# A change to a kernel

A Trainium2 kernel in raw Bass. Each change is traced through the code before it is run; then its result is given, and at the end why.

## The inputs

From the reference program:

~~~python
kernel_name = 'mk_vit_tower_cls_d1_tok_img256_r4_bac19c'
~~~

The reference program's inputs, by name, type and shape:

~~~text
x: float32 [8, 64, 128, 64]
cls_tok: float32 [1, 1, 64]
L0_tok_W: float32 [64, 1152]
L0_attn_WQ: float32 [64, 64]
L0_attn_WK: float32 [64, 64]
L0_attn_WV: float32 [64, 64]
L0_ffn_Wr: float32 [64, 8]
L0_ffn_br: float32 [8]
L0_ffn_W1: float32 [8, 64, 64]
L0_ffn_b1: float32 [8, 64]
L0_ffn_g1: float32 [8, 64]
L0_ffn_be1: float32 [8, 64]
L0_ffn_m1: float32 [8, 64]
L0_ffn_v1: float32 [8, 64]
L0_ffn_W2: float32 [8, 64, 64]
L0_ffn_b2: float32 [8, 64]
L0_ffn_g2: float32 [8, 64]
L0_ffn_be2: float32 [8, 64]
L0_ffn_m2: float32 [8, 64]
L0_ffn_v2: float32 [8, 64]
L0_ffn_Wo: float32 [8, 64, 64]
L0_ffn_bo: float32 [8, 64]
~~~

## The kernel

This version passes the check below. Parts that the changes do not touch are left out, as marked.

~~~python
from contextlib import ExitStack
import numpy as np
import concourse.bass as bass
from concourse import mybir
F32 = mybir.dt.float32
F32R = mybir.dt.float32r
ALU = mybir.AluOpType
ACT = mybir.ActivationFunctionType
AX = mybir.AxisListType.X
NB, C, T, V = 8, 64, 128, 64
D = 64
NTOK = 16
PATCH = 16
STEP = 8
S = V * NTOK
NT = S // 128
# ... lines 17 to 19 left out
NEXP, NPAIR = 8, 4
CH = 512
QG = 4
SCALE = 1.0 / np.sqrt(D)
# ... lines 24 to 26 left out
def dft_table():
# ... lines 28 to 36 left out
    for half in range(2):
        for r in range(4):
            out[64 * half:64 * half + 64, r] = flat[4 * half + r]
# ... lines 40 to 43 left out
def tower(nc, x, cls_tok, tok_W, WQ, WK, WV, Wr, br, W1, b1, g1, be1, m1, v1,
          W2, b2, g2, be2, m2, v2, Wo, bo, ident_in, dft_in, out):
    ctx = ExitStack()
    def sb(name, shape, dt=F32):
        return ctx.enter_context(nc.sbuf_tensor(name, shape, dt))
    def pb(name, shape, dt=F32):
        return ctx.enter_context(nc.psum_tensor(name, shape, dt))
    def sem(name):
        return ctx.enter_context(nc.semaphore(name))
# ... lines 53 to 59 stand in the diff
        xc = sb("xc", [128, NT, D])
        e32 = [sb(f"e32_{i}", [128, NT, D]) for i in range(2)]
        prod = sb("prod", [128, NT, 2, D])
        xc2 = sb("xc2", [128, NT, D])
# ... lines 64 to 66 left out
        eT = [sb(f"eT{i}", [128, S], F32R) for i in range(2)]
        Gh = sb("Gh", [128, S], F32R)
        Gl = sb("Gl", [128, S], F32R)
        EP = sb("EP", [128, 3, S])
        PT = [sb(f"PT{g}", [128, 4 * (g + 1), CH]) for g in range(2)]
        UT = sb("UT", [128, CH])
        half_m = UT
        pv = sb("pv", [128, QG, D])
        ot = sb("ot", [128, QG, D])
        E2T = sb("E2T", [128, NB, CH])
        h1 = sb("h1", [128, 2, NPAIR, CH])
        t2b = sb("t2b", [128, NPAIR, CH])
        ident = sb("ident", [128, 128])
# ... lines 80 to 89 left out
        c0B = sb("c0B", [128, D])
        c1B = sb("c1B", [128, D])
        e0T = sb("e0T", [64, 128])
        ag = sb("ag", [128, 2, D])
# ... lines 94 to 103 stand in the diff
        bn = sb("bn", [128, 5, 2, NPAIR])
        bnr = sb("bnr", [10 * NPAIR, 128])
        bn_s = sb("bn_s", [128, 2, NPAIR])
        bn_c = sb("bn_c", [128, 2, NPAIR])
        s1, c1 = bn_s[:, 0, :], bn_c[:, 0, :]
        onesf = sb("onesf", [128, 128])
# ... lines 110 to 117 left out
        pz = sb("pz", [128, 5, QG])
        cst = sb("cst", [128, 16])
        gl9 = sb("gl9", [128, 9, NEXP])
        gw9 = sb("gw9", [128, 9, NEXP])
        gs9 = sb("gs9", [128, 3, 9])
        f64 = sb("f64", [64, 128])
        clsS = sb("clsS", [8, 16])
        h2c = sb("h2c", [8, D])
        ccx = sb("ccx", [8, D])
# ... lines 127 to 137 stand in the diff
        WTo = EPs[:, 2560:2560 + 512].rearrange("p (d g) -> p d g", d=D)
        prE = prod[:, :, :, :].rearrange("p a b c -> p (a b c)")[:, 0:640].rearrange("p (d g) -> p d g", d=D)
        prO = Z[:, 0:512].rearrange("p (d g) -> p d g", d=D)
        sumE = e232[:, 0:5, :]
        sumO = xc2[:, 0:5, :]
# ... lines 143 to 153 stand in the diff
        M0 = pb("M0", [128, CH])
        M1 = pb("M1", [128, CH])
        L1p = [[Sp[i][:, CH * c:CH * c + CH] for c in range(2)] for i in range(2)]
        L2p = [PTp[0], PTp[1]]
        ld_first, ld_w, ld_x, ld_ffn, ld_bn, st_cls = (
            sem(n) for n in "ld_first ld_w ld_x ld_ffn ld_bn st_cls".split())
        wt_copied, evn_mul, evn_sum, odd_mul, odd_sum = (
            sem(n) for n in "wt_copied evn_mul evn_sum odd_mul odd_sum".split())
        y_ready, z_done, zt_ready, h_done = (
            sem(n) for n in "y_ready z_done zt_ready h_done".split())
        n1_sum, n1_mean, n1_cent, n1_sq, n1_ss, n1_var, n1_rstd = (
            sem(n) for n in "n1_sum n1_mean n1_cent n1_sq n1_ss n1_var n1_rstd".split())
        e_done, eh_done, el_done, prod_done, sr_done, r0_done = (
            sem(n) for n in "e_done eh_done el_done prod_done sr_done r0_done".split())
        et_ready, et_done, g_ready, gh_done, gl_done = (
            sem(n) for n in "et_ready et_done g_ready gh_done gl_done".split())
        s_ready, max_done, negm_done, exp_done, tri_done, p_done, pt_ready, pt_done = (
            sem(n) for n in "s_ready max_done negm_done exp_done tri_done p_done pt_ready pt_done".split())
        u_ready, u_done, o_ready, p0_arg, p0_exp, p0_done, tot_done, rinv_done = (
            sem(n) for n in "u_ready u_done o_ready p0_arg p0_exp p0_done tot_done rinv_done".split())
        a0_done, ot_done, pv_done, pvs_done, h2_done = (
            sem(n) for n in "a0_done ot_done pv_done pvs_done h2_done".split())
        n2_sum, n2_mean, n2_cent, n2_sq, n2_ss, n2_var, n2_rstd = (
            sem(n) for n in "n2_sum n2_mean n2_cent n2_sq n2_ss n2_var n2_rstd".split())
        e2_done, feat_done, e2t_ready, e2t_done = (
            sem(n) for n in "e2_done feat_done e2t_ready e2t_done".split())
        passed_pool, passed_dve = (
            sem(n) for n in "passed_pool passed_dve".split())
        l1_ready, h1_done, l2_ready, t_done = (
            sem(n) for n in "l1_ready h1_done l2_ready t_done".split())
        l3_ready, y_done, tr_ready, oa_done, o_done, hw_done = (
# ... lines 185 to 202 stand in the diff
            engine, = (steps for steps in once.values() if step in steps)
            return [0, *(place + 1 for place, name in enumerate(engine) if name == step)][max(n, 0)]
        def at(value):
            return max(value, 0) if isinstance(value, int) else value
        def bc(ap, n):
            return ap.unsqueeze(2).to_broadcast([ap.shape[0], ap.shape[1], n])
        def bct(ap, n):
            return ap.unsqueeze(1).to_broadcast([ap.shape[0], n, ap.shape[1]])
        def Hb(b, t0=0, n=NT):
            return H[:, bass.ds(b, 1), t0 * D:(t0 + n) * D].rearrange("p a (t d) -> p (a t) d", d=D)
        def chunks(t):
            if t < QG:
                return [(t, 0, t + 1)]
            return [(QG + 2 * (t - QG), 0, QG), (QG + 2 * (t - QG) + 1, QG, t - QG + 1)]
        NCH = 12
        block = ctx.enter_context(nc.Block())
        @block.sync
        def _(sp):
            sp.dma_start(Wraw, tok_W.rearrange("d (g c) -> d g c", c=C)).then_inc(ld_first, 16)
            sp.dma_start(dft[:, :, :], dft_in.rearrange("p (r g) -> p r g", r=5)).then_inc(ld_first, 16)
            sp.dma_start(ident[:, :], ident_in).then_inc(ld_first, 16)
            for n, src in enumerate((WQ, WK, WV)):
                sp.dma_start(qkv[:, n, :], src).then_inc(ld_w, 16)
            sp.dma_start(c0B[:, :], cls_tok[0, :, :].to_broadcast([128, D])).then_inc(ld_w, 16)
            for n, src in enumerate((g1, g2, v1, v2, b1, b2, m1, m2, be1, be2)):
                sp.dma_start(bnr[NPAIR * n:NPAIR * n + NPAIR, :], src.rearrange("(a s) k -> a (s k)", s=2)).then_inc(ld_bn, 16)
            def load_x(b):
                sp.wait_ge(y_ready, at(b))
                for half in range(2):
                    src = x[bass.ds(b, 1), :, :, :].rearrange("a c (j h r) v -> (a c) j h (r v)", h=2, r=4)
                    sp.dma_start(X[64 * half:64 * half + 64, :, :, :].rearrange("p j r v -> p j (r v)"),
                                 src[:, :, half, :]).then_inc(ld_x, 16)
            load_x(0)
# ... lines 236 to 248 stand in the diff
            with sp.Fori(1, NB) as b:
                load_x(b)
            def store(k, b, c):
                sp.wait_ge(o_done, at(k + 2))
                dst = out[bass.ds(b, 1), 1 + CH * c:1 + CH * (c + 1), :].rearrange("a (t p) d -> p (a t) d", p=128)
                sp.dma_start(dst, O32[c][:, :, :]).then_inc(st_half[c], 16)
            sp.wait_ge(o_done, 1)
            sp.dma_start(out[:, 0, :], Oc[:, :]).then_inc(st_cls, 16)
            with sp.Fori(0, NB) as b:
                store(2 * b, b, 0)
                store(2 * b + 1, b, 1)
            sp.wait_ge(st_half[0], at(16 * NB))
            sp.wait_ge(st_half[1], at(16 * NB))
            sp.wait_ge(st_cls, 16)
        @block.gpsimd
        def _(pool):
# ... lines 265 to 271 stand in the diff
            pool.wait_ge(ld_first, 48)
            pool.wait_ge(wt_copied, 3)
            for r in range(5):
                pool.wait_ge(odd_sum, at(r))
                pool.tensor_tensor(prO, WTo, bct(dft[:, r, 2 * EVEN:NRI], D), ALU.mult).then_inc(odd_mul, 1)
            pool.wait_ge(dve_steps, nth("c_ss", 1))
            pool.tensor_scalar(st[:, 2, 0:1], st[:, 1, 0:1], 1.0 / D, EPS_LN, ALU.mult, ALU.add).then_inc(pool_steps, 1)
            pool.wait_ge(pool_steps, nth("c_var", 1))
            pool.wait_ge(pool_steps, nth("const_set", 1))
            pool.tensor_tensor(st[:, 3, 0:1], st[:, 2, 0:1], half_m[:, 0:1], ALU.pow).then_inc(pool_steps, 1)
            pool.wait_ge(act_steps, nth("bn_Tc", 1))
            pool.tensor_scalar(bn[:, 1, :, :], bn[:, 1, :, :], 1.0, EPS_BN, ALU.mult, ALU.add).then_inc(pool_steps, 1)
            pool.tensor_tensor(bn[:, 2, :, :], bn[:, 2, :, :], bn[:, 3, :, :], ALU.subtract).then_inc(pool_steps, 1)
            pool.wait_ge(pool_steps, nth("bn_var", 1))
            pool.tensor_tensor(bn[:, 1, :, :], bn[:, 1, :, :], half_m[:, 0:2 * NPAIR].rearrange("p (l a) -> p l a", l=2),
                               ALU.pow).then_inc(pool_steps, 1)
            pool.wait_ge(pool_steps, nth("bn_rstd", 1))
            pool.tensor_tensor(bn_s[:, :, :], bn[:, 1, :, :], bn[:, 0, :, :], ALU.mult).then_inc(pool_steps, 1)
            pool.wait_ge(pool_steps, nth("bn_scale", 1))
            pool.tensor_tensor(bn[:, 2, :, :], bn[:, 2, :, :], bn_s[:, :, :], ALU.mult).then_inc(pool_steps, 1)
# ... lines 292 to 306 stand in the diff
                pool.wait_ge(n1_ss, at(b + 1))
                pool.sem_inc(passed_pool)
                pool.tensor_scalar(st[:, 2, :], st[:, 1, :], 1.0 / D, EPS_LN, ALU.mult, ALU.add).then_inc(n1_var, 1)
# ... lines 310 to 317 left out
            def ln1_prod(b, q):
# ... lines 319 to 323 left out
                pool.tensor_tensor(prod[:, :, :, :],
                                   e32[q][:, :, :].unsqueeze(2).to_broadcast([128, NT, 2, D]),
                                   ag[:, :, :].unsqueeze(1).to_broadcast([128, NT, 2, D]),
                                   ALU.mult).then_inc(prod_done, 1)
# ... lines 328 to 333 left out
            def add_rest(b, g):
                pool.wait_ge(a0_done, at(2 * b + g + 1))
                pool.sem_inc(passed_pool)
                pool.tensor_tensor(pv[:, :, :], bc(pz[:, 4, :], D), bct(v0B[:, :], QG), ALU.mult).then_inc(pv_done, 1)
# ... lines 338 to 340 left out
                pool.tensor_tensor(hb, hb, pv[:, :, :], ALU.add).then_inc(pvs_done, 1)
# ... lines 342 to 345 left out
                pool.tensor_tensor(hb, hb, ot[:, :, :], ALU.add).then_inc(h2_done, 1)
            def ln2_rstd(b):
                pool.wait_ge(n2_ss, at(b + 1))
                pool.sem_inc(passed_pool)
                pool.tensor_scalar(st2[:, 2, :], st2[:, 1, :], 1.0 / D, EPS_LN, ALU.mult, ALU.add).then_inc(n2_var, 1)
# ... lines 351 to 414 left out
        def _(act):
            def copy(dst, src):
                return act.activation(dst, src, ACT.Copy)
# ... lines 418 to 442 left out
            def z_copy(b):
                act.wait_ge(y_ready, at(b + 1))
                act.wait_ge(zt_ready, at(b))
                copy(Zv, M0[:, :].rearrange("p (n v) -> p v n", n=NTOK)).then_inc(z_done, 1)
# ... lines 447 to 450 left out
            def ln1_sq(b, q):
                act.wait_ge(n1_cent, at(b + 1))
                act.wait_ge(u_ready, at(2 * (b - 1)))
                act.activation(e32[q][:, :, :], xc[:, :, :], ACT.Square).then_inc(n1_sq, 1)
            def ln1_high(b, q):
                act.wait_ge(e_done, at(b + 1))
                act.wait_ge(et_ready, at(2 * b))
                copy(ehl[:, :, 0:D], e32[q][:, :, :]).then_inc(eh_done, 1)
            def et_copy(b, q, c):
                act.wait_ge(et_ready, at(2 * b + c + 1))
                copy(eT[q][:, CH * c:CH * c + CH], M0[:, :]).then_inc(et_done, 1)
            def gh(b, c):
                act.wait_ge(g_ready, at(2 * b + c + 1))
                act.wait_ge(s_ready, at(8 * (b - 1) + 4 * c + 4))
                copy(Gh[:, CH * c:CH * c + CH], M0[:, :]).then_inc(gh_done, 1)
            def expo(b, q, t):
# ... lines 467 to 469 left out
                act.activation(EP[:, t % 2, 0:n], Sp[t % 2][:, 0:n], ACT.Exp, bias=negm[q][:, t:t + 1],
                               scale=SCALE).then_inc(exp_done, 1)
            def pt_copy(b, t):
                for i, k0, n in chunks(t):
# ... lines 474 to 477 left out
                    copy(PT[g][:, k0:k0 + n, 128 * tq:128 * tq + 128],
                         PTp[i % 2][:, 0:128 * n].rearrange("p (k q) -> p k q", q=128)).then_inc(pt_done, 1)
            def u_copy(b, g):
                act.wait_ge(u_ready, at(2 * b + g + 1))
                act.wait_ge(o_ready, at(2 * b + g))
                copy(UT[:, :], M1[:, :]).then_inc(u_done, 1)
# ... lines 484 to 486 left out
            def ln2_sq(b):
# ... lines 488 to 490 left out
                act.activation(e232[:, :, :], xc2[:, :, :], ACT.Square).then_inc(n2_sq, 1)
            def e2t_copy(b):
                act.wait_ge(e2t_ready, at(b + 1))
# ... lines 494 to 502 stand in the diff
            gh(0, 0)
            gh(0, 1)
            expo(0, 0, 0)
# ... lines 506 to 555 left out
            copy(e2cT[:, :], M1[0:64, 0:8]).then_inc(act_steps, 1)
            for c in range(2):
                act.wait_ge(pe_steps, nth("q_fT", c + 1))
                act.activation(FT[:, CH * c:CH * c + CH], Sp[0][0:64, CH * c:CH * c + CH], ACT.Copy, scale=1.0 / NB)\
                    .then_inc(act_steps, 1)
            act.wait_ge(pe_steps, nth("q_cm", 1))
            copy(f64[:, :], Sp[1][0:64, CH:CH + 128]).then_inc(act_steps, 1)
            act.wait_ge(dve_steps, nth("q_sub", 1))
            act.activation(gl9[:, :, :], gl9[:, :, :], ACT.Exp).then_inc(act_steps, 1)
            for c in range(3):
                act.wait_ge(pe_steps, nth("q_wT", c + 1))
                n = QG if c < 2 else 1
# ... lines 568 to 586 stand in the diff
                               scale=s1[:, p:p + 1]).then_inc(act_steps, 1)
# ... lines 588 to 594 stand in the diff
            h1_next(0)
            y_copy(0, 0)
            y_copy(0, 1)
# ... lines 598 to 605 left out
        @block.vector
        def _(dve):
            dve.wait_ge(ld_first, 48)
            dve.tensor_copy(identR[:, :], ident[:, :]).then_inc(dve_steps, 1)
# ... lines 610 to 612 left out
            dve.tensor_scalar(st[:, 0, 0:1], st[:, 0, 0:1], -1.0 / D, None, ALU.mult).then_inc(dve_steps, 1)
            dve.wait_ge(dve_steps, nth("c_mean", 1))
            dve.tensor_scalar(c1B[:, :], c0B[:, :], st[:, 0, 0:1], None, ALU.add).then_inc(dve_steps, 1)
            dve.wait_ge(wt_copied, 2)
            for r in range(5):
                dve.wait_ge(evn_sum, at(r))
                dve.tensor_tensor(prE, WTe, bct(dft[:, r, 0:2 * EVEN], D), ALU.mult).then_inc(evn_mul, 1)
# ... lines 620 to 625 left out
            dve.tensor_tensor(Wef[:, :, 0, :], sumE, sumO, ALU.add).then_inc(dve_steps, 1)
# ... lines 627 to 632 left out
            dve.wait_ge(pool_steps, nth("c_rstd", 1))
            dve.tensor_scalar(e0B[:, :], c1B[:, :], st[:, 3, 0:1], None, ALU.mult).then_inc(dve_steps, 1)
            dve.wait_ge(act_steps, nth("c_vecc", 2))
            dve.wait_ge(dve_steps, nth("c_e0", 1))
# ... lines 637 to 644 stand in the diff
                dve.reduce_sum(st[:, 0, :], Hb(b), AX).then_inc(n1_sum, 1)
                dve.wait_ge(n1_sum, at(b + 1))
                dve.tensor_scalar(st[:, 0, :], st[:, 0, :], -1.0 / D, None, ALU.mult).then_inc(n1_mean, 1)
                dve.wait_ge(n1_mean, at(b + 1))
                dve.tensor_tensor(xc[:, :, :], Hb(b), bc(st[:, 0, :], D), ALU.add).then_inc(n1_cent, 1)
# ... lines 650 to 652 left out
            def ln1_e(b, q):
                dve.wait_ge(n1_rstd, at(b + 1))
                dve.tensor_tensor(e32[q][:, :, :], xc[:, :, :], bc(st[:, 3, :], D), ALU.mult).then_inc(e_done, 1)
# ... lines 656 to 664 left out
            def smax(b, q, t):
                dve.wait_ge(s_ready, at(8 * b + t + 1))
                dve.reduce_max(rmax[:, t:t + 1], Sp[t % 2][:, :], AX).then_inc(max_done, 1)
                dve.wait_ge(max_done, at(8 * b + t + 1))
                dve.tensor_scalar(negm[q][:, t:t + 1], rmax[:, t:t + 1], sr[q][:, t, 0:1], -SCALE,
                                  ALU.max, ALU.mult).then_inc(negm_done, 1)
# ... lines 671 to 677 left out
            def class_arg(b, q, g):
                ts = slice(QG * g, QG * g + QG)
                dve.wait_ge(pv_done, at(2 * b + g))
                dve.scalar_tensor_tensor(out=pz[:, 0, :], in0=sr[q][:, ts, 0], scalar=SCALE, in1=negm[q][:, ts],
                                         op0=ALU.mult, op1=ALU.add).then_inc(p0_arg, 1)
            def p0_rest(b, q, g):
                ts = slice(QG * g, QG * g + QG)
                dve.wait_ge(p0_exp, at(2 * b + g + 1))
                dve.scalar_tensor_tensor(out=pz[:, 2, :], in0=sr[q][:, ts, 0], scalar=0.0, in1=pz[:, 1, :],
                                         op0=ALU.not_equal, op1=ALU.mult).then_inc(p0_done, 1)
                dve.wait_ge(p0_done, at(2 * b + g + 1))
                dve.wait_ge(p_done, at(8 * b + 4 * g + 4))
                dve.scalar_tensor_tensor(out=pz[:, 3, :], in0=rsum[q][:, ts], scalar=EPS_SUM, in1=pz[:, 2, :],
                                         op0=ALU.add, op1=ALU.add).then_inc(tot_done, 1)
# ... lines 692 to 694 left out
                dve.tensor_tensor(pz[:, 4, :], pz[:, 2, :], pz[:, 3, :], ALU.mult).then_inc(a0_done, 1)
            def o_norm(b, g):
                dve.wait_ge(o_ready, at(2 * b + g + 1))
                dve.wait_ge(h2_done, at(2 * b + g))
                dve.tensor_tensor(ot[:, :, :], M1[:, 0:QG * D].rearrange("p (t d) -> p t d", d=D), bc(pz[:, 3, :], D),
                                  ALU.mult).then_inc(ot_done, 1)
            def ln2_centre(b):
# ... lines 702 to 705 left out
                dve.tensor_scalar(st2[:, 0, :], st2[:, 0, :], -1.0 / D, None, ALU.mult).then_inc(n2_mean, 1)
                dve.wait_ge(n2_mean, at(b + 1))
                dve.tensor_tensor(xc2[:, :, :], Hb(b), bc(st2[:, 0, :], D), ALU.add).then_inc(n2_cent, 1)
# ... lines 709 to 711 left out
            def ln2_e(b):
                dve.wait_ge(n2_rstd, at(b + 1))
                dve.tensor_tensor(e2tok, xc2[:, :, :].rearrange("p (c i) d -> p c i d", c=2),
                                  st2[:, 3, :].rearrange("p (c i) -> p c i", c=2).unsqueeze(3).to_broadcast([128, 2, QG, D]),
                                  ALU.mult).then_inc(e2_done, 1)
            ln1_centre(0)
            ln1_ss(0, 0)
            ln1_e(0, 0)
            ln1_sr(0, 0)
# ... lines 721 to 726 stand in the diff
                        smax(b, q, t + 1)
                    elif not last:
                        smax(b + 1, 1 - q, 0)
# ... lines 730 to 770 left out
            dve.reduce_max(clsS[:, 0:1], PTp[0][0:8, 0:128], AX).then_inc(dve_steps, 1)
            dve.wait_ge(dve_steps, nth("k_max", 1))
            dve.tensor_scalar(clsS[:, 1:2], clsS[:, 0:1], w00[0:8, 0:1], -SCALE, ALU.max, ALU.mult).then_inc(dve_steps, 1)
            dve.wait_ge(dve_steps, nth("k_max2", 1))
            dve.scalar_tensor_tensor(out=clsS[:, 2:3], in0=w00[0:8, 0:1], scalar=SCALE, in1=clsS[:, 1:2],
                                     op0=ALU.mult, op1=ALU.add).then_inc(dve_steps, 1)
            dve.wait_ge(act_steps, nth("k_exp", 1))
            dve.scalar_tensor_tensor(out=clsS[:, 4:5], in0=w00[0:8, 0:1], scalar=0.0, in1=clsS[:, 3:4],
                                     op0=ALU.not_equal, op1=ALU.mult).then_inc(dve_steps, 1)
            dve.wait_ge(dve_steps, nth("k_p0", 1))
            dve.tensor_scalar(clsS[:, 5:6], clsS[:, 4:5], EPS_SUM, None, ALU.add).then_inc(dve_steps, 1)
# ... lines 782 to 784 left out
            dve.tensor_tensor(clsS[:, 6:7], clsS[:, 4:5], clsS[:, 5:6], ALU.mult).then_inc(dve_steps, 1)
# ... lines 786 to 789 left out
            dve.reduce_sum(clsS[:, 7:8], h2c[:, :], AX).then_inc(dve_steps, 1)
            dve.wait_ge(dve_steps, nth("k_sum", 1))
            dve.tensor_scalar(clsS[:, 8:9], clsS[:, 7:8], -1.0 / D, None, ALU.mult).then_inc(dve_steps, 1)
            dve.wait_ge(dve_steps, nth("k_mean", 1))
            dve.tensor_scalar(ccx[:, :], h2c[:, :], clsS[:, 8:9], None, ALU.add).then_inc(dve_steps, 1)
            dve.wait_ge(act_steps, nth("k_sq", 1))
            dve.reduce_sum(clsS[:, 9:10], e2c[:, :], AX).then_inc(dve_steps, 1)
            dve.wait_ge(pool_steps, nth("k_rstd", 1))
            dve.tensor_scalar(e2c[:, :], ccx[:, :], clsS[:, 11:12], None, ALU.mult).then_inc(dve_steps, 1)
            dve.wait_ge(pe_steps, nth("q_lg", 1))
            dve.tensor_tensor(gl9[:, :, :], Sp[1][:, 0:72].rearrange("p (t e) -> p t e", e=NEXP), bct(brB[:, :], 9),
                              ALU.add).then_inc(dve_steps, 1)
            dve.wait_ge(dve_steps, nth("q_lgb", 1))
            dve.reduce_max(gs9[:, 0, :], gl9[:, :, :], AX).then_inc(dve_steps, 1)
            dve.wait_ge(dve_steps, nth("q_mx", 1))
            dve.tensor_tensor(gl9[:, :, :], gl9[:, :, :], bc(gs9[:, 0, :], NEXP), ALU.subtract).then_inc(dve_steps, 1)
            dve.wait_ge(act_steps, nth("q_exp", 1))
            dve.reduce_sum(gs9[:, 1, :], gl9[:, :, :], AX).then_inc(dve_steps, 1)
            dve.wait_ge(dve_steps, nth("q_sum", 1))
            dve.reciprocal(gs9[:, 2, :], gs9[:, 1, :]).then_inc(dve_steps, 1)
            dve.wait_ge(dve_steps, nth("q_rc", 1))
# ... lines 811 to 867 stand in the diff
        def _(pe):
            ON = dict(start=True, stop=True)
            pe.wait_ge(ld_first, 48)
            order = [NF * i + g for i in range(2) for g in range(0, NF, 2)] + [NF * i + g for i in range(2) for g in range(1, NF, 2)]
            for n, gidx in enumerate(order):
                bank, c0 = (Sp[0], D * n) if n < 5 else (Sp[0], CH + D * (n - 5)) if n < 10 else (Sp[1], D * (n - 10))
                for row in (0, 64):
                    ins = pe.matmul(bank[row:row + 64, c0:c0 + D], Wraw[:, gidx, :], ident[0:64, 0:64], **ON)
# ... lines 876 to 879 left out
            pe.transpose(M1[:, 320:360], bnr[:, :], ident[0:40, 0:40]).then_inc(pe_steps, 1)
            pe.matmul(M1[0:64, D:2 * D], qkv[:, 1, :], qkv[:, 0, :], **ON)
            for row in (0, 64):
                pe.matmul(M1[row:row + 64, 0:D], qkv[:, 0, :], qkv[:, 1, :], **ON)
                ins = pe.matmul(M1[row:row + 64, 2 * D:3 * D], qkv[:, 2, :], ident[0:64, 0:64], **ON)
# ... lines 885 to 929 left out
            def score(b, q, t):
                pe.wait_ge(gl_done, at(2 * b + 1 + t // QG))
                pe.wait_ge(p_done, at(8 * b + t - 1))
                for w_, first_ in ((Gh, True), (Gl, False)):
                    for n in range(1 if 2 <= t <= 5 else 2):
                        ins = pe.matmul(Sp[t % 2][:, CH * n:CH * n + CH], w_[:, 128 * t:128 * t + 128],
                                        eT[q][:, CH * n:CH * n + CH], start=first_, stop=not first_,
                                        skip_group_check=True)
# ... lines 938 to 946 left out
            def u_group(b, q, g):
                pe.wait_ge(pt_done, at(NCH * b + (NCH if g else QG)))
                pe.wait_ge(ot_done, at(2 * b + g))
                nk = QG * (g + 1)
                for k in range(nk):
                    q0 = 128 * max(0, k - QG * g)
                    half = slice(D * (k % 2), D * (k % 2) + D)
# ... lines 954 to 956 left out
            def o_group(b, g):
                pe.wait_ge(u_done, at(2 * b + g + 1))
                for i in range(QG):
                    rows = slice(0, D if g == 0 and i == 0 else 128)
                    ins = pe.matmul(M1[:, D * i:D * i + D], UT[rows, 128 * i:128 * i + 128], WVT[rows, :], **ON)
                ins.then_inc(o_ready, 1)
            def e2_turn(b):
                pe.wait_ge(e2_done, at(b + 1))
                for i in range(QG):
                    ins = pe.transpose(M1[:, 128 * i:128 * i + 128], e232[:, 2 * i:2 * i + 2, :], ident[:, :])
# ... lines 967 to 972 left out
            pe.transpose(M1[0:64, 3 * D:3 * D + 128], e0B[:, :], ident[:, :]).then_inc(pe_steps, 1)
            pe.wait_ge(act_steps, nth("c_e0Tc", 1))
            pe.matmul(M1[:, 0:D], e0T[:, :], AT32[:, :], **ON)
            pe.matmul(M1[:, D:2 * D], e0T[:, :], A32[0:64, :], **ON)
            pe.matmul(M1[:, 2 * D:3 * D], e0T[:, :], WVT[0:64, :], **ON).then_inc(pe_steps, 1)
            y_part(0, 2)
# ... lines 979 to 989 stand in the diff
            e_turn(0, 0, 1)
            pe.wait_ge(dve_steps, nth("al_done", 2))
            g_half(0, 0, 0)
            g_half(0, 0, 1)
            pe.wait_ge(act_steps, nth("c_vecc", 2))
# ... lines 995 to 1000 stand in the diff
                        score_right(b, q, t + 3)
                    if t < NT - 2:
                        score(b, q, t + 2)
# ... lines 1004 to 1054 left out
            pe.transpose(PTp[0][0:8, 0:128], r0max[:, :], ident[:, :]).then_inc(pe_steps, 1)
# ... lines 1056 to 1066 left out
            pe.transpose(M1[0:64, 0:8], e2c[:, :], ident[0:8, 0:8]).then_inc(pe_steps, 1)
            pe.matmul(Sp[1][0:64, CH:CH + 128], e2c[:, :], cst[0:8, 0:1].to_broadcast([8, 128]), **ON).then_inc(pe_steps, 1)
            pe.wait_ge(act_steps, nth("q_fc", 2))
            for t in range(NT):
                pe.matmul(Sp[1][:, NEXP * t:NEXP * t + NEXP], FT[:, 128 * t:128 * t + 128], Wr_s[:, :], **ON)
            pe.wait_ge(act_steps, nth("q_cmc", 1))
            pe.matmul(Sp[1][:, NEXP * NT:NEXP * NT + NEXP], f64[:, :], Wr_s[:, :], **ON).then_inc(pe_steps, 1)
            pe.wait_ge(dve_steps, nth("q_w", 1))
            pe.wait_ge(dve_steps, nth("k_max", 1))
            for c in range(3):
                if c == 2:
                    pe.wait_ge(act_steps, nth("q_wTc", 1))
                for i in range(QG if c < 2 else 1):
                    ins = pe.transpose(PTp[c % 2][0:8, 128 * i:128 * i + 128], gw9[:, QG * c + i, :], ident[:, :])
# ... lines 1081 to 1101 stand in the diff
                    rows = slice(64 * c, 64 * c + 64)
# ... lines 1103 to 1126 stand in the diff
            ins.then_inc(pe_steps, 1)
            layer1(0, 0)
# ... lines 1129 to 1176 stand in the diff
        'L0_ffn_b1', 'L0_ffn_g1', 'L0_ffn_be1', 'L0_ffn_m1', 'L0_ffn_v1', 'L0_ffn_W2', 'L0_ffn_b2', 'L0_ffn_g2',
        'L0_ffn_be2', 'L0_ffn_m2', 'L0_ffn_v2', 'L0_ffn_Wo', 'L0_ffn_bo']
_OUTS = [((NB, S + 1, D), 'float32')]
def kernel(**inputs):
# ... lines 1181 to 1192 left out
    for i, (shape, dtype) in enumerate(_OUTS):
# ... lines 1194 to 1199 left out
~~~

## The check

Each version is built for the chip and then run in the instruction-level simulator with its race detector on. The run must end, and the outputs must be finite and agree with the reference within bounds. A version can fail by a data race, a semaphore race, a deadlock, NaN or inf, wrong values, a read of memory that it has not written, or a refusal by the build. The simulator fills memory that was never written with NaN and refuses most reads of bytes that still belong to an earlier tile.

## Change 1, to the kernel above

~~~diff
--- before.py
+++ after.py
@@ -53,7 +53,7 @@
     with ctx:
         XW = sb("XW", [128, NPAIR * (S + 128)])
         X = XW[:, 0:4096].rearrange("p (j r v) -> p j r v", j=16, r=4)
-        WB = XW[:, :].rearrange("p (e s) -> p e s", e=NPAIR)
+        WB = XW[:, 0:4096].rearrange("p (e s) -> p e s", e=NEXP)
         Z = sb("Z", [128, S])
         Zv = Z[:, 0:CH].rearrange("p (v n) -> p v n", n=NTOK)
         H = sb("H", [128, NB, NT * D])
@@ -94,10 +94,10 @@
         v0B = sb("v0B", [128, D])
         w00 = sb("w00", [128, 1])
         W1f = sb("W1f", [128, NEXP * D])
-        W2f = sb("W2f", [128, NPAIR, 128])
-        Wof = sb("Wof", [128, NPAIR, D])
-        c2sel = sb("c2sel", [128, NPAIR * NEXP])
-        negc2 = sb("negc2", [128, NPAIR])
+        W2f = sb("W2f", [128, NPAIR, D])
+        Wof = sb("Wof", [128, NEXP, D])
+        c2sel = sb("c2sel", [64, NEXP * NEXP])
+        negc2 = sb("negc2", [128, NEXP])
         Wr_s = sb("Wr_s", [64, NEXP])
         bo_s = sb("bo_s", [NEXP, D])
         brB = sb("brB", [128, NEXP])
@@ -127,11 +127,11 @@
         e2c = sb("e2c", [8, D])
         e2cT = sb("e2cT", [64, 8])
         h1c = sb("h1c", [128, NPAIR, 8])
-        t2c = sb("t2c", [128, NPAIR, 8])
-        yTc = sb("yTc", [128, 8])
+        t2c = sb("t2c", [64, NEXP, 8])
+        yTc = sb("yTc", [64, 8])
         Oc = sb("Oc", [8, D])
         Hs = H[:, 2:8, :].rearrange("p b n -> p (b n)")
-        dgs, s2B = (Hs[:, CH * i:CH * (i + 1)] for i in range(2))
+        dgs, s2B = Hs[:, 0:CH], Hs[:, CH:CH + NPAIR * D]
         EPs = EP[:, :, :].rearrange("p a n -> p (a n)")
         Wraw = EPs[0:64, 768:768 + NRI * C].rearrange("p (g c) -> p g c", c=C)
         WTe = EPs[:, 1920:1920 + 640].rearrange("p (d g) -> p d g", d=D)
@@ -143,11 +143,10 @@
         FT = Z[0:64, :]
         wT = EPs[0:NEXP, 0:9 * 128]
         gx = [EPs[:, 1152:2176].rearrange("p (t n) -> p t n", t=NT), prod[:, :, :, :].rearrange("p t s d -> p t (s d)")]
-        gx8 = xc2[:, :, :].rearrange("p t d -> p (t d)").rearrange("p (a n) -> p a n", a=NPAIR)
         e2tok = e232[:, :, :].rearrange("p (i c) d -> p c i d", c=2)
         ftok = feat[:, :, :].rearrange("p (c i) d -> p c i d", c=2)
         O32 = [xc[:, QG * i:QG * i + QG, :] for i in range(2)]
-        t2 = [EPs[:, 0:2048].rearrange("p (a n) -> p a n", a=NPAIR), t2b]
+        t2 = [(EPs[:, CH * e:CH * e + CH] if e < 4 else t2b[:, e - 4, :]) for e in range(NEXP)]
         yT = [UT, Z[:, 0:CH]]
         Sp = [pb(f"Sp{i}", [128, 2 * CH]) for i in range(2)]
         PTp = [pb(f"PTp{i}", [128, CH]) for i in range(2)]
@@ -185,18 +184,18 @@
             sem(n) for n in "l3_ready y_done tr_ready oa_done o_done hw_done".split())
         st_half = [sem(f"st_half{c}") for c in range(2)]
         once = {
-            "pool_steps": """const_set const_set const_set bn_z const_set c_var c_rstd bn_var bn_m bn_rstd bn_scale bn_ms bn_shift
-                bn_neg bn_c2z bn_c2 bn_c2 bn_diag bn_w2
+            "pool_steps": """const_set const_set const_set const_set c_var c_rstd bn_var bn_m bn_rstd bn_scale bn_ms bn_shift
+                bn_c2z bn_diag bn_w2
                 k_h1 k_h2 k_var k_rstd""".split(),
             "act_steps": """a_copied a_copied a_copied bn_Tc ah_done ah_done c_sq c_e0Tc c_vecc c_vecc
-                bn_row
-                k_exp k_sq k_eTc q_fc q_fc q_cmc q_exp q_wTc q_wTc q_wTc q_bcc q_bcc q_bcc q_bcc q_bcc
+                bn_row bn_neg bn_neg bn_c2 bn_c2
+                k_exp k_sq k_eTc q_fc q_fc q_cmc q_exp q_wTc q_wTc q_wTc q_bcc q_bcc q_bcc q_bcc
                 c_h1 c_h1 c_h1 c_h1 c_y""".split(),
             "dve_steps": """tabR c_sum c_mean c_cent wef_done wef_done al_done al_done c_ss c_e0 c_w00p c_w00 bn_bo
                 k_max k_max2 k_neg k_p0 k_tot k_rc k_a0 k_sum k_mean k_cent k_ss k_e2
-                q_lgb q_mx q_sub q_sum q_rc q_w q_gx q_gx q_gx q_gx q_gx q_wbc c_t""".split(),
+                q_lgb q_mx q_sub q_sum q_rc q_w q_gx q_gx q_gx q_gx q_wbc c_t""".split(),
             "pe_steps": """wraw_T wraw_T wraw_T bn_T a_ready c_e0T c_vec bn_rows bn_c2wo k_r0T q_fT q_fT k_eT q_cm q_lg
-                q_wT q_wT q_wT q_bc q_bc q_bc q_bc q_bc q_wb c_l1 c_l2 c_l3 c_tr""".split(),
+                q_wT q_wT q_wT q_bc q_bc q_bc q_bc q_wb c_l1 c_l2 c_l3 c_tr""".split(),
         }
         pool_steps, act_steps, dve_steps, pe_steps = (sem(engine) for engine in once)
         def nth(step, n):
@@ -236,13 +235,11 @@
             for half in range(2):
                 sp.dma_start(W1f[64 * half:64 * half + 64, :].rearrange("p (e h) -> p e h", e=NEXP),
                                W1.rearrange("e d h -> d e h")).then_inc(ld_ffn, 16)
-            sp.wait_ge(pool_steps, nth("bn_z", 1))
             for half in range(2):
-                sp.dma_start(W2f[64 * half:64 * half + 64, :, 64 * half:64 * half + 64],
+                sp.dma_start(W2f[64 * half:64 * half + 64, :, :],
                                W2.rearrange("(a s) h k -> s h a k", s=2)[half, :, :, :]).then_inc(ld_ffn, 16)
             for half in range(2):
-                sp.dma_start(Wof[64 * half:64 * half + 64, :, :],
-                               Wo.rearrange("(a s) h k -> s h a k", s=2)[half, :, :, :]).then_inc(ld_ffn, 16)
+                sp.dma_start(Wof[64 * half:64 * half + 64, :, :], Wo.rearrange("e h k -> h e k")).then_inc(ld_ffn, 16)
             sp.dma_start(Wr_s[:, :], Wr).then_inc(ld_ffn, 16)
             sp.dma_start(bo_s[:, :], bo).then_inc(ld_ffn, 16)
             sp.dma_start(brB[:, :], br.rearrange("(a e) -> a e", a=1).to_broadcast([128, NEXP])).then_inc(ld_ffn, 16)
@@ -265,7 +262,6 @@
             pool.memset(half_m[:, :], -0.5).then_inc(pool_steps, 1)
             pool.memset(onesf[:, :], 1.0).then_inc(pool_steps, 1)
             pool.memset(cst[:, :], 1.0 / NB).then_inc(pool_steps, 1)
-            pool.memset(W2f[:, :, :], 0.0).then_inc(pool_steps, 1)
             pool.wait_ge(pool_steps, nth("const_set", 3))
             pool.memset(cst[:, 8:16], -0.5).then_inc(pool_steps, 1)
             pool.memset(feat[:, :, :], 0.0).then_inc(feat_done, 1)
@@ -292,15 +288,8 @@
             pool.wait_ge(pool_steps, nth("bn_ms", 1))
             pool.tensor_tensor(bn_c[:, :, :], bn[:, 2, :, :], bn[:, 4, :, :], ALU.add).then_inc(pool_steps, 1)
             pool.wait_ge(pool_steps, nth("bn_shift", 1))
-            pool.tensor_scalar(negc2[:, :], bn_c[:, 1, :], -1.0, 0.0, ALU.mult, ALU.add).then_inc(pool_steps, 1)
             pool.memset(c2sel[:, :], 0.0).then_inc(pool_steps, 1)
             pool.wait_ge(pool_steps, nth("bn_c2z", 1))
-            for s in range(2):
-                rows = slice(64 * s, 64 * s + 64)
-                pool.wait_ge(pool_steps, nth("bn_c2", s))
-                pool.tensor_scalar(c2sel[rows, s:NPAIR * NEXP:NEXP + 2], bn_c[rows, 1, :], 1.0, 0.0,
-                                   ALU.mult, ALU.add).then_inc(pool_steps, 1)
-            pool.wait_ge(pool_steps, nth("bn_c2", 2))
             pool.tensor_tensor(dgs.rearrange("p (a n) -> p a n", a=NPAIR), bct(ident[:, :], NPAIR), bc(bn_s[:, 1, :], 128),
                                ALU.mult).then_inc(pool_steps, 1)
             def ln1_rstd(b):
@@ -494,9 +483,14 @@
                 copy(E2T[:, bass.ds(b, 1), :], M1[:, :].unsqueeze(1)).then_inc(e2t_done, 1)
             z_copy(0)
             h_copy(0)
+            ln1_sq(0, 0)
             act.wait_ge(pe_steps, nth("bn_rows", 1))
-            copy(s2B, PTp[0][:, :]).then_inc(act_steps, 1)
-            ln1_sq(0, 0)
+            copy(s2B, PTp[0][:, 0:NPAIR * D]).then_inc(act_steps, 1)
+            act.wait_ge(pool_steps, nth("bn_c2z", 1))
+            for s, c2 in enumerate((PTp[0][:, 256:260], PTp[1][:, 256:260])):
+                act.activation(negc2[:, s:NEXP:2], c2, ACT.Copy, scale=-1.0).then_inc(act_steps, 1)
+            for s, c2 in enumerate((PTp[0][0:64, 256:260], PTp[1][0:64, 256:260])):
+                copy(c2sel[:, (NEXP + 1) * s::2 * (NEXP + 1)], c2).then_inc(act_steps, 1)
             ln1_high(0, 0)
             et_copy(0, 0, 0)
             et_copy(0, 0, 1)
@@ -568,19 +562,17 @@
                 copy(wT[:, CH * c:CH * c + 128 * n], PTp[c % 2][0:8, 0:128 * n]).then_inc(act_steps, 1)
             for i in range(NPAIR):
                 act.wait_ge(pe_steps, nth("q_bc", i + 1))
-                copy(WB[:, i, 0:S], Sp[i % 2][:, :]).then_inc(act_steps, 1)
-            act.wait_ge(pe_steps, nth("q_bc", NPAIR + 1))
-            copy(WB[:, :, S:S + 128], M0[:, :].rearrange("p (e s) -> p e s", e=NPAIR)).then_inc(act_steps, 1)
+                copy(WB[:, 2 * i:2 * i + 2, :], Sp[i % 2][:, :].rearrange("p (e s) -> p e s", e=2)).then_inc(act_steps, 1)
             def h1_pair(b, p):
                 for c in range(2):
                     act.wait_ge(l1_ready, at(8 * b + 2 * p + c + 1))
-                    act.wait_ge(l2_ready, at(8 * b + 2 * p + c - 7))
+                    act.wait_ge(l2_ready, at(8 * b + 2 * p - 6))
                     act.activation(h1[:, c, p, :], L1p[p % 2][c], ACT.Relu, bias=c1[:, p:p + 1],
                                    scale=s1[:, p:p + 1]).then_inc(h1_done, 1)
             def y_copy(b, c):
-                act.wait_ge(l3_ready, at(2 * b + c + 1))
+                act.wait_ge(l3_ready, at(4 * b + 4))
                 act.wait_ge(tr_ready, at(2 * b + c - 1))
-                copy(yT[c][:, :], M0[:, :]).then_inc(y_done, 1)
+                copy(yT[c][:, :], (M0, M1)[c][:, :]).then_inc(y_done, 1)
             act.wait_ge(pe_steps, nth("c_l1", 1))
             for p in range(NPAIR):
                 act.activation(h1c[:, p, :], M1[:, 8 * p:8 * p + 8], ACT.Relu, bias=c1[:, p:p + 1],
@@ -588,7 +580,7 @@
             for p in range(NPAIR):
                 h1_pair(0, p)
             act.wait_ge(pe_steps, nth("c_l3", 1))
-            copy(yTc[:, :], M1[:, 32:40]).then_inc(act_steps, 1)
+            copy(yTc[:, :], M1[0:64, 32:40]).then_inc(act_steps, 1)
             def h1_next(b):
                 for p in range(NPAIR):
                     h1_pair(b + 1, p)
@@ -637,8 +629,6 @@
             dve.tensor_tensor(c1B[:, :], e0B[:, :], ag[:, 1, :], ALU.mult).then_inc(dve_steps, 1)
             dve.wait_ge(dve_steps, nth("c_w00p", 1))
             dve.reduce_sum(w00[:, :], c1B[:, :], AX).then_inc(dve_steps, 1)
-            dve.wait_ge(pe_steps, nth("bn_c2wo", 1))
-            dve.tensor_tensor(bo_s[:, :], PTp[1][0:NEXP, 0:D], bo_s[:, :], ALU.add).then_inc(dve_steps, 1)
             def ln1_centre(b):
                 dve.wait_ge(h_done, at(b + 1))
                 dve.sem_inc(passed_dve)
@@ -721,6 +711,8 @@
             gl(0, 0)
             gl(0, 1)
             smax(0, 0, 0)
+            dve.wait_ge(pe_steps, nth("bn_c2wo", 1))
+            dve.tensor_tensor(bo_s[:, :], PTp[1][0:NEXP, 0:D], bo_s[:, :], ALU.add).then_inc(dve_steps, 1)
             def body(b, q, first=False, last=False):
                 for t in range(NT):
                     if t < NT - 1:
@@ -811,57 +803,51 @@
             dve.tensor_tensor(gw9[:, :, :], gl9[:, :, :], bc(gs9[:, 2, :], NEXP), ALU.mult).then_inc(dve_steps, 1)
             dve.wait_ge(dve_steps, nth("q_w", 1))
             def spread(i):
-                w_ = gw9[:, 0:NT, 2 * i:2 * i + 2].unsqueeze(3).to_broadcast([128, NT, 2, D])
-                dve.tensor_copy(gx[i % 2].rearrange("p t (s d) -> p t s d", s=2), w_).then_inc(dve_steps, 1)
+                for s in range(2):
+                    w_ = gw9[:, 0:NT, 2 * i + s].rearrange("p (c j) -> p j c", c=2).unsqueeze(3).to_broadcast([128, QG, 2, D])
+                    ins = dve.tensor_copy(gx[i % 2][:, QG * s:QG * s + QG, :].rearrange("p j (c d) -> p j c d", c=2), w_)
+                ins.then_inc(dve_steps, 1)
             spread(0)
             spread(1)
-            dve.tensor_copy(gx8.rearrange("p a (s d) -> p (a s) d", s=2), bc(gw9[:, NT, :], D)).then_inc(dve_steps, 1)
             for i in (2, 3):
                 dve.wait_ge(pe_steps, nth("q_bc", i - 1))
                 spread(i)
             dve.wait_ge(pe_steps, nth("q_wb", 1))
             dve.tensor_copy(wob[:, 0:NT, :], M1[:, :].rearrange("p (t d) -> p t d", d=D))
             dve.tensor_copy(wob[:, NT, :], PTp[1][:, 128:128 + D]).then_inc(dve_steps, 1)
-            def gated(b, p, c):
-                dve.wait_ge(l2_ready, at(8 * b + 2 * p + c + 1))
-                dve.wait_ge(l3_ready, at(2 * b + c - 1))
-                dve.scalar_tensor_tensor(out=t2[c][:, p, :], in0=L2p[c][:, :], scalar=negc2[:, p:p + 1],
-                                         in1=WB[:, p, CH * c:CH * c + CH], op0=ALU.max, op1=ALU.mult).then_inc(t_done, 1)
+            def gated(b, p):
+                for s in range(2):
+                    e = 2 * p + s
+                    dve.wait_ge(l2_ready, at(8 * b + e + 1))
+                    dve.wait_ge(l3_ready, at(4 * b + p - 3))
+                    dve.scalar_tensor_tensor(out=t2[e], in0=L2p[s][:, :], scalar=negc2[:, e:e + 1], in1=WB[:, e, :],
+                                             op0=ALU.max, op1=ALU.mult).then_inc(t_done, 1)
             def out_add(b, c):
                 dve.wait_ge(tr_ready, at(2 * b + c + 1))
                 dve.wait_ge(hw_done, at(2 * b + c + 2))
                 dve.wait_ge(st_half[c], at(16 * b))
-                y = M1[:, :].rearrange("p (t s d) -> p t s d", s=2, d=D)
+                y = (M0, M1)[c][:, :].rearrange("p (t s d) -> p t s d", s=2, d=D)
                 dve.tensor_tensor(O32[c][:, :, :], y[:, :, 0, :], Hb(b, QG * c, QG), ALU.add).then_inc(oa_done, 1)
-                dve.wait_ge(oa_done, at(2 * b + c + 2))
+                dve.wait_ge(oa_done, at(2 * b + c + 1))
                 dve.tensor_tensor(O32[c][:, :, :], y[:, :, 1, :], O32[c][:, :, :], ALU.add).then_inc(o_done, 1)
-            dve.wait_ge(act_steps, nth("q_bcc", 5))
+            dve.wait_ge(act_steps, nth("q_bcc", 4))
             dve.wait_ge(pe_steps, nth("c_l2", 1))
-            for p in range(NPAIR):
-                ins = dve.scalar_tensor_tensor(out=t2c[:, p, :], in0=M0[:, 8 * p:8 * p + 8], scalar=negc2[:, p:p + 1],
-                                               in1=WB[:, p, S:S + 8], op0=ALU.max, op1=ALU.mult)
+            for e in range(NEXP):
+                ins = dve.scalar_tensor_tensor(out=t2c[:, e, :], in0=(M0, PTp[1])[e % 2][0:64, 8 * (e // 2):8 * (e // 2) + 8],
+                                               scalar=negc2[0:64, e:e + 1], in1=gw9[0:64, NT, e:e + 1].to_broadcast([64, 8]),
+                                               op0=ALU.max, op1=ALU.mult)
             ins.then_inc(dve_steps, 1)
             dve.wait_ge(pe_steps, nth("c_tr", 1))
             dve.wait_ge(hw_done, 1)
-            dve.tensor_tensor(Oc[:, :], M0[0:8, 0:D], h2c[:, :], ALU.add).then_inc(oa_done, 1)
-            dve.wait_ge(oa_done, 1)
-            dve.tensor_tensor(Oc[:, :], M0[0:8, D:2 * D], Oc[:, :], ALU.add).then_inc(o_done, 1)
-            def gated_all(b, prev=True):
-                gated(b, 0, 0)
-                gated(b, 0, 1)
-                if prev:
-                    out_add(b - 1, 0)
-                gated(b, 1, 0)
-                gated(b, 1, 1)
-                gated(b, 2, 0)
-                if prev:
-                    out_add(b - 1, 1)
-                gated(b, 2, 1)
-                gated(b, 3, 0)
-                gated(b, 3, 1)
-            gated_all(0, prev=False)
+            dve.tensor_tensor(Oc[:, :], M0[0:8, 0:D], h2c[:, :], ALU.add).then_inc(o_done, 1)
+            def gated_all(b):
+                for p in range(NPAIR):
+                    gated(b, p)
+            gated_all(0)
             with dve.Fori(1, NB) as b:
                 gated_all(b)
+                out_add(b - 1, 0)
+                out_add(b - 1, 1)
             out_add(NB - 1, 0)
             out_add(NB - 1, 1)
         @block.tensor
@@ -979,11 +965,13 @@
             y_part(0, 3)
             z_turn(0)
             pe.wait_ge(pool_steps, nth("bn_diag", 1))
-            pe.matmul(PTp[0][:, :], onesf[:, :], dgs, **ON).then_inc(pe_steps, 1)
-            pe.wait_ge(ld_ffn, 16 * 9)
-            for p in range(NPAIR):
-                ins = pe.matmul(PTp[1][0:NEXP, 0:D], c2sel[:, NEXP * p:NEXP * p + NEXP], Wof[:, p, :],
-                                start=(p == 0), stop=(p == NPAIR - 1))
+            for s in range(2):
+                pe.matmul(PTp[0][64 * s:64 * s + 64, 0:NPAIR * D], onesf[:, 0:64],
+                          dgs.rearrange("p (a n) -> p a n", a=NPAIR)[:, :, 64 * s:64 * s + 64], **ON)
+            for c in range(2):
+                for s in range(2):
+                    rows = slice(64 * s, 64 * s + 64)
+                    ins = pe.matmul(PTp[s][64 * c:64 * c + 64, 256:260], ident[rows, rows], bn_c[rows, 1, :], **ON)
             ins.then_inc(pe_steps, 1)
             pe.wait_ge(dve_steps, nth("tabR", 1))
             e_turn(0, 0, 0)
@@ -995,6 +983,12 @@
             score(0, 0, 0)
             score(0, 0, 1)
             score_right(0, 0, 2)
+            pe.wait_ge(ld_ffn, 16 * 9)
+            pe.wait_ge(act_steps, nth("bn_c2", 2))
+            for e in range(NEXP):
+                ins = pe.matmul(PTp[1][0:NEXP, 0:D], c2sel[:, NEXP * e:NEXP * e + NEXP], Wof[0:64, e, :],
+                                start=(e == 0), stop=(e == NEXP - 1))
+            ins.then_inc(pe_steps, 1)
             def body(b, q, first=False, last=False, y_next=True):
                 for t in range(NT):
                     if t <= 2:
@@ -1081,21 +1075,18 @@
                 ins.then_inc(pe_steps, 1)
             pe.wait_ge(act_steps, nth("k_eTc", 1))
             for i in range(NPAIR):
-                pe.wait_ge(dve_steps, nth("q_gx", (1, 2, 4, 5)[i]))
+                pe.wait_ge(dve_steps, nth("q_gx", i + 1))
                 pe.wait_ge(act_steps, nth("q_bcc", i - 1))
                 for t in range(NT):
                     ins = pe.transpose(Sp[i % 2][:, 128 * t:128 * t + 128], gx[i % 2][:, t, :], ident[:, :])
                 ins.then_inc(pe_steps, 1)
-            for i in range(NPAIR):
-                ins = pe.transpose(M0[:, 128 * i:128 * i + 128], gx8[:, i, :], ident[:, :])
-            ins.then_inc(pe_steps, 1)
             pe.wait_ge(act_steps, nth("q_wTc", 3))
             for t in range(NT + 1):
                 dst = M1[:, D * t:D * t + D] if t < NT else PTp[1][:, 128:128 + D]
                 ins = pe.matmul(dst, wT[:, 128 * t:128 * t + 128], bo_s[:, :], **ON)
             ins.then_inc(pe_steps, 1)
             pe.wait_ge(dve_steps, nth("q_wbc", 1))
-            pe.wait_ge(act_steps, nth("q_bcc", 5))
+            pe.wait_ge(act_steps, nth("q_bcc", 4))
             pe.wait_ge(pool_steps, nth("bn_w2", 1))
             def layer1(b, p):
                 for c in range(2):
@@ -1103,24 +1094,29 @@
                     pe.wait_ge(h1_done, at(8 * b + 2 * p + c - 3))
                     pe.matmul(L1p[p % 2][c], W1f[rows, 128 * p:128 * p + 128],
                               E2T[rows, b, :], **ON).then_inc(l1_ready, 1)
-            def layer2(b, p, c):
-                pe.wait_ge(t_done, at(8 * b + 2 * p + c - 1))
-                pe.wait_ge(h1_done, at(8 * b + 2 * p + c + 1))
-                pe.matmul(L2p[c][:, :], W2f[:, p, :], h1[:, c, p, :], **ON).then_inc(l2_ready, 1)
-            def out3(p):
-                return slice(64 * (p % 2), 64 * (p % 2) + 64)
-            def layer3(b, c):
-                pe.wait_ge(y_done, at(2 * b + c))
-                pe.wait_ge(t_done, at(8 * b + c + 7))
-                for p in range(NPAIR):
-                    ins = pe.matmul(M0[out3(p), :], Wof[:, p, :], t2[c][:, p, :], start=(p < 2), stop=(p >= 2),
-                                    skip_group_check=True)
+            def layer2(b, p):
+                pe.wait_ge(t_done, at(8 * b + 2 * p))
+                pe.wait_ge(h1_done, at(8 * b + 2 * p + 2))
+                for c in range(2):
+                    for s in range(2):
+                        rows = slice(64 * s, 64 * s + 64)
+                        ins = pe.matmul(L2p[s][64 * c:64 * c + 64, :], W2f[rows, p, :], h1[rows, c, p, :], **ON)
+                        if c == 1:
+                            ins.then_inc(l2_ready, 1)
+            def layer3(b, j):
+                if j == 0:
+                    pe.wait_ge(o_done, at(2 * b + 1))
+                pe.wait_ge(t_done, at(8 * b + 2 * j + 2))
+                for s in range(2):
+                    for c in range(2):
+                        rows = slice(64 * c, 64 * c + 64)
+                        ins = pe.matmul((M0, M1)[c][64 * s:64 * s + 64, :], Wof[rows, 2 * j + s, :], t2[2 * j + s][rows, :],
+                                        start=(j == 0), stop=(j == NPAIR - 1), skip_group_check=True)
                 ins.then_inc(l3_ready, 1)
             def turn_out(b, c):
                 pe.wait_ge(y_done, at(2 * b + c + 1))
-                pe.wait_ge(o_done, at(2 * b + c + 1))
                 for i in range(QG):
-                    ins = pe.transpose(M1[:, 128 * i:128 * i + 128], yT[c][:, 128 * i:128 * i + 128], ident[:, :])
+                    ins = pe.transpose((M0, M1)[c][:, 128 * i:128 * i + 128], yT[c][:, 128 * i:128 * i + 128], ident[:, :])
                 ins.then_inc(tr_ready, 1)
             for p in range(NPAIR):
                 ins = pe.matmul(M1[:, 8 * p:8 * p + 8], W1f[0:64, 128 * p:128 * p + 128], e2cT[:, :], **ON)
@@ -1129,48 +1125,43 @@
             layer1(0, 1)
             for p in range(NPAIR):
                 pe.wait_ge(act_steps, nth("c_h1", p + 1))
-                ins = pe.matmul(M0[:, 8 * p:8 * p + 8], W2f[:, p, :], h1c[:, p, :], **ON)
+                for s in range(2):
+                    rows = slice(64 * s, 64 * s + 64)
+                    ins = pe.matmul((M0, PTp[1])[s][0:64, 8 * p:8 * p + 8], W2f[rows, p, :], h1c[rows, p, :], **ON)
             ins.then_inc(pe_steps, 1)
             layer1(0, 2)
             pe.wait_ge(dve_steps, nth("c_t", 1))
-            for p in range(NPAIR):
-                ins = pe.matmul(M1[out3(p), 32:40], Wof[:, p, :], t2c[:, p, :], start=(p < 2), stop=(p >= 2),
+            for e in range(NEXP):
+                ins = pe.matmul(M1[0:64, 32:40], Wof[0:64, e, :], t2c[:, e, :], start=(e == 0), stop=(e == NEXP - 1),
                                 skip_group_check=True)
             ins.then_inc(pe_steps, 1)
             layer1(0, 3)
             pe.wait_ge(act_steps, nth("c_y", 1))
-            pe.transpose(M0[0:8, 0:128], yTc[:, :], ident[:, :]).then_inc(pe_steps, 1)
+            pe.transpose(M0[0:8, 0:64], yTc[:, :], ident[0:64, 0:64]).then_inc(pe_steps, 1)
             def block(b, prev=True, nxt=True):
+                layer2(b, 0)
                 if prev:
                     layer3(b - 1, 0)
-                layer2(b, 0, 0)
+                    layer3(b - 1, 1)
+                layer2(b, 1)
                 if prev:
-                    layer3(b - 1, 1)
-                layer2(b, 0, 1)
+                    layer3(b - 1, 2)
+                    layer3(b - 1, 3)
+                layer2(b, 2)
                 if nxt:
                     layer1(b + 1, 0)
+                    layer1(b + 1, 1)
+                layer2(b, 3)
                 if prev:
                     turn_out(b - 1, 0)
-                layer2(b, 1, 0)
-                layer2(b, 1, 1)
-                if nxt:
-                    layer1(b + 1, 1)
-                layer2(b, 2, 0)
-                if prev:
                     turn_out(b - 1, 1)
-                layer2(b, 2, 1)
                 if nxt:
                     layer1(b + 1, 2)
-                layer2(b, 3, 0)
-                layer2(b, 3, 1)
-                if nxt:
                     layer1(b + 1, 3)
-            block(0, prev=False)
-            pe.wait_ge(o_done, 1)
-            for b in range(1, NB):
-                block(b, nxt=b < NB - 1)
-            layer3(NB - 1, 0)
-            layer3(NB - 1, 1)
+            for b in range(NB):
+                block(b, prev=b > 0, nxt=b < NB - 1)
+            for j in range(NPAIR):
+                layer3(NB - 1, j)
             turn_out(NB - 1, 0)
             turn_out(NB - 1, 1)
 _INS = ['x', 'cls_tok', 'L0_tok_W', 'L0_attn_WQ', 'L0_attn_WK', 'L0_attn_WV', 'L0_ffn_Wr', 'L0_ffn_br', 'L0_ffn_W1',
~~~

### Trace

1. Hunks in order.
- `WB` becomes 8 experts × 512. `W2f` loses its zero blocks, `Wof` holds 8 experts twice, and `c2sel`, `negc2`, `t2c`, `yTc` are reshaped.
- `s2B` shrinks to 256 columns, `gx8` goes, and `t2` becomes eight 512-column tiles.
- Step lists change: `bn_z` goes, `bn_neg`/`bn_c2` move to ACT, and there are four `q_gx`, `q_bc`, `q_bcc`.
- SP drops the `bn_z` wait. Pool drops the memset and three operations. ACT gains five copies from PTp[0]/PTp[1], after `ln1_sq(0, 0)`.
- DVE moves the `bo_s` add. `spread`, `gated`, `out_add` and the class path are rewritten.
- PE gets new bn matmuls, a later c2·Wo product, split layers 2 and 3, and a new block order.

2. Step lists against code. Pool issues three constants, waits for `nth("const_set", 3)`, and issues a fourth: four entries. `bn_shift`, `bn_c2z`, `bn_diag` follow in list order. ACT issues one `bn_row`, two `bn_neg`, two `bn_c2`; PE issues `bn_rows` then `bn_c2wo` before the body; DVE issues `bn_bo` before `k_max`. The later lists have four `q_gx`, four `q_bc`, four `q_bcc`. The counts agree.

3. Does W2f need the removed memset? Two DMAs fill partitions 0-63 and 64-127, each `[64, 4, 64]`, the whole new shape. Wof is likewise filled in both halves. `ld_ffn` still gets nine DMAs, matching `16 * 9`. Nothing is left unwritten. The Pool line that scales W2f is left out, so its exact view cannot be traced.

4. The scale rows. `dgs[p,a,n]` is ident times `bn_s[p,1,a]`. For s=1, `onesf[:, 0:64]` sums over 128 rows of `[:, :, 64:128]`, so rows 64-127 of PTp[0] column (a,k) hold s2 of expert 2a+1. Width is 4·64=256, equal to `s2B`. Both halves use all array rows and different column halves.

5. The c2 copies. Output `PTp[s][64c:64c+64, 256:260]` uses input rows 64s. Could row tiles meet in one bank? s=0 goes only to PTp[0], s=1 only to PTp[1]; the Trainium skill's PSUM page forbids different row tiles in one bank at once. The preceding full-height matmul shares rows 0-63 with the s=0 tile. `start` clears bits, not the data at 0:256. `bn_c` is ready because `bn_diag` follows `bn_shift`. Closed.

6. c2sel: `[64, 64]`, columns 9s::18. s=0 gives 0,18,36,54; s=1 gives 9,27,45,63. Four each, column 9e, so slice 8e:8e+8 has c2 of e in column e. The ACT wait on `bn_c2z` orders the memset first. PE waits `bn_c2` 2, which covers every ACT read of PTp[1] before it is overwritten. DVE reads the result before `smax(0,0,1)`, so the second exponential, and with it the first transpose into PTp[1], comes later. The ACT copies of PTp[0] precede `expo(0,0,0)`.

7. Could the moved waits block the start? PE reaches `bn_rows` needing only Pool. ACT's `ln1_sq(0,0)` needs DVE's `n1_cent`, which no longer waits for c2·Wo. PE waits for `bn_c2` after score work, while ACT issues those copies before `ln1_high(0,0)`. No cycle in the printed lines.

8. Gates. `spread(i)` puts slot 4s+j, column 64c+d, to the gate of tile 4c+j, expert 2i+s. Transposed, partition 64c+d and column 512s+128j+token result, and ACT writes `WB[:, 2i+s, :]`. This matches E2T's halves. spread(2) waits q_bc 1 and spread(3) waits q_bc 2, so the gx buffers are free; PE at i=2 waits q_bcc 1 and at i=3 waits q_bcc 2, so Sp is free. The first copy in a spread has no increment, but VectorE is FIFO and the second carries it. The operands have three free dimensions.

9. Class path. M0 takes s=0 and PTp[1] takes s=1, both in partitions 0-63. The increment sits on the last matmul, and matmuls complete in order. `gw9[0:64, NT, e]` is the same on every partition, since `f64` was made by a broadcast mean. c_l3 accumulates eight experts in M1[0:64, 32:40] after `c_h1` 4. The transpose of yTc `[64,8]` against ident 64 gives `[8,64]`. Oc is one add and one `o_done`; PTp[1] is reused only after `c_t`.

10. Layer 2. For p=0 of b=0: rows 64s into PTp[s], columns halves c. Increments come on c=1 for s=0, then s=1, so e waits 8b+e+1: 1, 2. Reuse waits t_done 8b+2p: at b=3, p=2, 28, exactly gated(3,1). h1 overwrite waits 8b+2p-6, which is layer2(b-1,p) complete.

11. Layer 3. Row tile c always goes to bank M0/M1[c]; s picks partitions. `start` at j=0 clears only that half's quadrants, and four products accumulate per half. `t_done` 8b+2j+2 covers both experts. t2 reuse waits 4b+p-3: b=1,p=0 gives 1, layer3(0,0). For b=7,p=3 it is 28, layer3(6,3). EPs 0:2048 overlaps wT and gx[0], closed by q_wb and `q_bcc` 4.

12. M0/M1 handover. y_copy waits 4b+4, turn_out waits its y_done, and out_add waits tr_ready. layer3(b,0) waits o_done 2b+1: b=0 the class, b=7 is 15, out_add(6,1). The `oa_done` wait is 2b+c+1, right because the class no longer increments it. Stores wait k+2, also consistent.

13. Deadlock over a middle trip, b=3. layer2(3,0) needs gated(2,3). layer3(2,0) needs o_done 5, out_add(1,1), which DVE runs after gated_all(2), with tr_ready from block 2. gated(3,0) needs layer3(2,0), issued before layer2(3,1), which needs gated(3,0). gated(3,1), (3,2), (3,3) need layer3 parts already issued. turn_out(2,*) needs y_copy(2), after ACT's h1_next(2), whose layer1(3,3) was in block 2. First trip: h1_next(0) uses layer1(1,3) from block 0. Last: layer3(7,0) waits for DVE's out_add(6,1), whose turn_out was in block 7. The ACT loop between is left out; the printed h1_next-then-y_copy order is consistent with this.

14. Space grows: W2f -1024, Wof +1024, c2sel +128, negc2 +16, t2c +128 bytes per partition, too little to matter.

15. Weighing: no fault survives. The riskiest new access is layer 3 writing both M0 and M1 while DVE may still read the previous output; `pe.wait_ge(o_done, at(2 * b + 1))` closes it. Residual risk lies in the unseen Pool line on W2f and the unseen ACT loop. A pass is the forecast.

Verdict before the run: it passes the check (chance of passing: 80 in 100).

### Result

The version passed the check.

## Why change 1 passed

A near version deadlocked:

~~~text
DeadlockException: Deadlock detected!
simulate(): machine quiescent with 6 timeline(s) still parked — deadlock:
  Core 0: DVE waits for PE, PE waits for DVE.
  The program has branches, so an instruction said to be still to come may never run.
  Core 0: DVE is stuck at I-2090 (TensorScalarPtr, kernel.py:823): l3_ready (Sem171) is 0 and must be >= 1. PE I-3764 (Matmult, kernel.py:1113) would add 1, but comes 12 instructions after I-3750, where PE is stuck; 7 more instructions would add to it.
[cut]
~~~

From that version to this one:

~~~diff
--- before.py
+++ after.py
@@ -571,5 +571,5 @@
                                    scale=s1[:, p:p + 1]).then_inc(h1_done, 1)
             def y_copy(b, c):
-                act.wait_ge(l3_ready, at(b + 1))
+                act.wait_ge(l3_ready, at(4 * b + 4))
                 act.wait_ge(tr_ready, at(2 * b + c - 1))
                 copy(yT[c][:, :], (M0, M1)[c][:, :]).then_inc(y_done, 1)
@@ -820,5 +820,5 @@
                     e = 2 * p + s
                     dve.wait_ge(l2_ready, at(8 * b + e + 1))
-                    dve.wait_ge(l3_ready, at(b))
+                    dve.wait_ge(l3_ready, at(4 * b + p - 3))
                     dve.scalar_tensor_tensor(out=t2[e], in0=L2p[s][:, :], scalar=negc2[:, e:e + 1], in1=WB[:, e, :],
                                              op0=ALU.max, op1=ALU.mult).then_inc(t_done, 1)
@@ -1113,6 +1113,5 @@
                         ins = pe.matmul((M0, M1)[c][64 * s:64 * s + 64, :], Wof[rows, 2 * j + s, :], t2[2 * j + s][rows, :],
                                         start=(j == 0), stop=(j == NPAIR - 1), skip_group_check=True)
-                if j == NPAIR - 1:
-                    ins.then_inc(l3_ready, 1)
+                ins.then_inc(l3_ready, 1)
             def turn_out(b, c):
                 pe.wait_ge(y_done, at(2 * b + c + 1))
~~~

The change lets DVE refill the `t2` tiles while PE still reads the previous batch, and PE interleaves the two batches. In batch 1, PE issues `layer3(b - 1, 0)` and `layer3(b - 1, 1)`, then `layer2(b, 1)`, which waits for `t_done` 10. That needs `gated(1, 0)`, which waits for `l3_ready`.

Here the wait is `at(4 * b + p - 3)`, so 1, and every `layer3` call increments. `layer3(0, 0)` has already supplied it. For p = 1, 2, 3 the waits are 2, 3, 4, and each matching call stands before the `layer2` that needs the result.

The near version counted whole batches. It waited for `at(b)`, also 1, but incremented only when `j == NPAIR - 1`. That increment belongs to `layer3(0, 3)`, behind `layer2(1, 1)`, which waits for DVE. The message fits: DVE is stuck with `l3_ready` at 0, and the adding PE instruction comes 12 after I-3750. Seven more additions are the remaining batches. I-3750 is likely in `layer2(1, 1)`; the printed part of the message does not name its wait.

The deciding rule comes from code and message: a queue stuck on a wait never reaches an increment issued later on it. A chip run was not run.

The trace in hindsight. The forecast was right. Steps 11 and 13 decide it: the first pins 1 and 28 to `layer3(0,0)` and `layer3(6,3)`, the second shows for b=3 that `layer3(2,0)` stands ahead of the `layer2(3,1)` that needs it. Step 15 ranks the M0/M1 reuse first, though the near version broke at the `t2` handover, which the trace did close.

Step 1 is false in "ACT gains five copies": four are new (two `negc2`, two `c2sel`); the `s2B` copy was there and only moved and narrowed. This changed nothing. Step 7 is false in "PE reaches `bn_rows` needing only Pool": on the same queue PE first waits for ACT, at `pe.wait_ge(act_steps, nth("c_e0Tc", 1))`. Only the wait directly before the new matmuls, on `bn_diag`, is on Pool. This did not change the forecast either.

Step 3 (W2f scaling), step 6 (order of PTp[1] reuse) and step 13 (ACT loop) rest partly on left-out lines. The pass settles these doubts for the simulator only.

To carry over. When a change interleaves one batch's last layer with the next batch's refills, match each buffer wait to the increment of the very call that frees it, and check that this call is issued before any wait on the same queue that depends on the refill.
